# A change to a kernel

A Trainium2 kernel in raw Bass. Each change is traced through the code before it is run; then its result is given, and at the end why.

## The inputs

From the reference program:

~~~python
kernel_name = 'mk_decoder_preln_d1_seqx_r8_2adb53'
~~~

The reference program's inputs, by name, type and shape:

~~~text
x: float32 [32, 64, 512]
ctx_4096: float32 [32, 64, 512]
pos_BxS2: int32 [32, 64]
mask_BxSxS2_ik0: int32 [32, 64, 64]
L0_attn_in_proj_w: float32 [512, 2048]
L0_attn_conv_w: float32 [1024, 4]
L0_attn_conv_b: float32 [1024]
L0_attn_x_proj_w: float32 [64, 1024]
L0_attn_dt_proj_w: float32 [1024, 32]
L0_attn_dt_bias: float32 [1024]
L0_attn_A_log: float32 [1024, 16]
L0_attn_D_param: float32 [1024]
L0_attn_out_proj_w: float32 [512, 1024]
L0_attn_dt_ln_w: float32 [32]
L0_attn_B_ln_w: float32 [16]
L0_attn_C_ln_w: float32 [16]
L0_xattn_Wq: float32 [512, 4096]
L0_xattn_Wk: float32 [512, 1024]
L0_xattn_Wv: float32 [512, 1024]
L0_xattn_Wo: float32 [4096, 512]
L0_ffn_A_w: float32 [512, 512]
L0_ffn_B_w: float32 [512, 512]
L0_ffn_Wq_w: float32 [16, 512]
L0_ffn_keys: float32 [64, 16]
~~~

## The kernel

This version passes the check below. Parts that the changes do not touch are left out, as marked.

~~~python
from contextlib import ExitStack
import numpy as np
import concourse.bass as bass
from concourse import mybir
F32 = mybir.dt.float32
I32 = mybir.dt.int32
U32 = mybir.dt.uint32
BF16 = mybir.dt.bfloat16
ALU = mybir.AluOpType
ACT = mybir.ActivationFunctionType
AX = mybir.AxisListType
P = 128
BATCH, SEQ, E = 32, 64, 512
NTOK = BATCH * SEQ
T = 512
NBLK = NTOK // T
TT = T // P
NB = T // SEQ
KE = E // P
DIN, NS, KC, R = 1024, 16, 4, 32
DT_TILES = DIN // P
SSM = R + 2 * NS
HEADS, KVH, D = 32, 8, 128
PAIRS = HEADS // 2
# ... lines 25 to 28 left out
NCH = 4
# ... lines 30 to 35 left out
        self.sem = ctx.enter_context(nc.semaphore(name))
        self.per = per
    def upto(self, block, index):
        return block * self.per + (index + 1 + LEAD)
class Chain:
    def __init__(self, eng, stage, block):
        self.eng, self.stage, self.block, self.n = eng, stage, block, 0
    def __call__(self, ins):
        ins.then_inc(self.stage.sem, 1)
        self.n += 1
    def wait(self):
        self.eng.wait_ge(self.stage.sem, self.stage.upto(self.block, self.n - 1))
    def end(self):
        assert self.n == self.stage.per, (self.n, self.stage.per)
def build(nc, a, out):
    ctx = ExitStack()
    with ctx:
        def sb(name, shape, dt=F32):
            return ctx.enter_context(nc.sbuf_tensor(name, shape, dt))
# ... lines 55 to 58 left out
        scr = nc.dram_tensor("bc_rows", (NBLK, 2, NS, T), F32, kind="Internal").ap()
        xm = sb("xm", [P, TT, E])
        xr = sb("xr", [P, TT, E])
        xa = sb("xa", [P, TT, E])
        xnT = sb("xnT", [P, KE, T])
        qT = sb("qT", [P, KE, T])
        ctxT = sb("ctxT", [P, KE, T])
# ... lines 66 to 71 stand in the diff
        wa = sb("wa", [P, 2, KE * 2 * P])
        wb = sb("wb", [P, 2, 2 * E])
        wk = sb("wk", [P, KE, D])
        wv = sb("wv", [P, KE, D])
        qp = sb("qp", [P, NB, 2 * SEQ])
        qr = sb("qr", [P, 2, T])
        kT = sb("kT", [P, T])
        kr = sb("kr", [P, T])
# ... lines 80 to 82 left out
        oT = sb("oT", [P, 2, T])
        cosT = sb("cosT", [P, T])
        sinT = sb("sinT", [P, T])
# ... lines 86 to 99 left out
        aneg = sb("aneg", [P, DT_TILES, NS])
# ... lines 101 to 112 left out
        negm = sb("negm", [P, TT])
        gs = sb("gs", [P, TT])
# ... lines 115 to 121 stand in the diff
        rq = kr[0:RD, :]
        rsc = pr[:, :, :].rearrange("p b k -> p (b k)")[:, 0:TT * EXPERTS].rearrange("p (t e) -> p t e", e=EXPERTS)
        gate = pr[:, :, :].rearrange("p b k -> p (b k)")[:, TT * EXPERTS:2 * TT * EXPERTS].rearrange(
# ... lines 125 to 136 stand in the diff
        s_x = sem("x_loaded")
        s_xr = sem("xr_loaded")
# ... lines 139 to 145 left out
        s_wa = [sem(f"wa_loaded{p}") for p in range(2)]
# ... lines 147 to 157 left out
        xnr = stage("xnT_ready", KE)
        inx = stage("in_proj_x", DT_TILES)
# ... lines 160 to 170 left out
        dtv = stage("dt_read", DT_TILES)
# ... lines 172 to 180 left out
        scd = stage("scan_done", NS * NCH)
        hcd = stage("state_times_c", NS * NCH)
        yad = stage("y_added", NS * NCH)
# ... lines 184 to 199 left out
        sd = stage("scores_done", PAIRS)
        srd = stage("scores_read", PAIRS)
        scf = stage("scores_prefilled", PAIRS)
        smx = stage("scores_max", PAIRS)
        exd = stage("exp_done", PAIRS)
        sum_ = stage("exp_summed", PAIRS)
        rcp = stage("sum_inverted", PAIRS)
# ... lines 207 to 226 left out
        zgr = stage("zT_ready", KE)
# ... lines 228 to 231 left out
        inz = stage("in_proj_z", DT_TILES)
        szr = stage("silu_z", DT_TILES)
        yr = stage("y_gated", DT_TILES)
        opd = stage("out_proj", TT)
        x1r = stage("x1_ready", TT)
        ln2 = stage("ln2_variance", 1)
        ln2r = stage("ln2_rstd", 1)
        ln2n = stage("ln2_done", TT)
        ln2t = stage("ln2_transposed", KE)
        qTr = stage("qT_ready", KE)
        ch_m = stage("dve_x1_norm", 2 * TT)
        wad = sem("wa_used")
        wbd = sem("wb_used")
        W_DT, W_KE = DT_TILES // 2, KE // 2
        def wa_base(i):
            if isinstance(i, int) and i == 0:
                return W_DT
            full = PAIRS + 2 * W_DT + W_KE
            return (i - 1) * full + (3 * W_DT - (W_DT if isinstance(i, int) and i == NBLK else 0))
        def wb_base(i):
            return 0 if isinstance(i, int) and i == 0 else (i - 1) * (PAIRS + W_DT + W_KE) + W_DT
        def wa_half(i):
            if isinstance(i, int):
                return wa_base(i) // 2
# ... lines 256 to 265 stand in the diff
        block = ctx.enter_context(nc.Block())
        s_hold = sem("held_on_its_own")
# ... lines 268 to 278 left out
        def steps(eng, one):
            with eng.Fori(0, NS // 2 - 1) as jj:
# ... lines 281 to 285 left out
        def _(eng):
            consts = [(xpw, a["xpw"]), (dtw, a["dtw"]), (rqw, a["rqw"]), (rkw, a["rkw"]), (lnw, a["lnw"]),
                      (cw, a["cw"]), (chan, a["chan"]), (aneg, a["alog"])]
            def load_wa(i, at, src):
                eng.wait_ge(wad, wa_base(i) + at + (LEAD - 1))
                eng.dma_start(wa[:, at % 2, :], src).then_inc(s_wa[at % 2], 16)
            def load_wa_j(i, at, jj, p, src):
                eng.wait_ge(wad, wa_base(i) + jj * 2 + (at + p + LEAD - 1))
                eng.dma_start(wa[:, p, :], src).then_inc(s_wa[p], 16)
            def load_wb(i, at, src):
                eng.wait_ge(wbd, wb_base(i) + at + (LEAD - 1))
                eng.dma_start(wb[:, at % 2, :], src).then_inc(s_wb[at % 2], 16)
            def load_wb_j(i, jj, o, src):
                eng.wait_ge(wbd, wb_base(i) + jj * 2 + (o + LEAD - 1))
# ... lines 300 to 302 left out
            for n in range(W_DT):
                if n >= 2:
                    eng.wait_ge(wad, LEAD + n - 1)
                eng.dma_start(wa[:, n % 2, :], a["wx"][n]).then_inc(s_wa[n % 2], 16)
                if n == 0:
# ... lines 308 to 314 stand in the diff
                    eng.wait_ge(vd.sem, vd.upto(blk, -1))
                    eng.dma_start(ctxT[:, :, :], a["ctx"][blk]).then_inc(s_ctx, 16)
# ... lines 317 to 319 left out
                    eng.wait_ge(srd.sem, srd.upto(blk, -1))
                    for h in range(2):
                        eng.dma_start(mask[h * SEQ:(h + 1) * SEQ, :, :], a["mask"][blk]).then_inc(s_mask, 16)
                    for n in range(2):
                        load_wa(i, n, a["wq"][n])
                    load_wb(i, 0, a["wo"][0])
                if mamba:
                    eng.wait_ge(sstr.sem, sstr.upto(i, 0))
                    eng.dma_start(scr[i].rearrange("c n t -> (c n) t"), ssmT[R:SSM, :]).then_inc(s_bcw, 16)
                    eng.wait_ge(s_bcw, i * 16 + 16)
# ... lines 330 to 336 stand in the diff
                        if not isinstance(i, int) or i > 1:
                            eng.wait_ge(outr.sem, outr.upto(blk, -1))
                        eng.dma_start(xa[:, :, :], xr[:, :, :]).then_inc(s_xa, 16)
                        eng.wait_ge(s_xa, blk * 16 + 16)
                    eng.dma_start(xr[:, :, :], a["x"][i]).then_inc(s_xr, 16)
                elif attn:
                    eng.wait_ge(ln2n.sem, ln2n.upto(blk, TT - 1))
                    eng.wait_ge(outr.sem, outr.upto(blk, -1))
                    eng.dma_start(xa[:, :, :], xr[:, :, :]).then_inc(s_xa, 16)
# ... lines 346 to 355 stand in the diff
                            else:
                                eng.wait_ge(vd.sem, vd.upto(blk, jj))
                                eng.dma_start(wv[:, :, :], a["wv"][jj + 1]).then_inc(s_wv, 16)
                    if attn and not (tail and p == 1):
                        load_wb_j(i, jj, p + 1, a["wo"][jj * 2 + (1 + p)])
                    if mamba and not tail:
                        eng.wait_ge(hcd.sem, hcd.upto(i, NCH * (p + 1) - 1) + jj * (2 * NCH))
                        eng.dma_start(bc[:, p, :, :], scr[i, :, jj * 2 + (2 + p), :].partition_broadcast(P)).then_inc(
# ... lines 364 to 387 stand in the diff
            iterations(eng, one)
            eng.wait_ge(s_out, 16 * NBLK + LEAD)
        @block.gpsimd
        def _(eng):
            lead(eng, ln1r, ssr, ln2r, ln3r, inr)
# ... lines 393 to 398 left out
            G.memset(dA[:, :, :], 0.0).then_inc(s_init, 1)
# ... lines 400 to 406 left out
            def one(i, mamba, attn, nxt):
# ... lines 408 to 416 left out
                def step(jj, p, tail):
                    if not mamba:
                        return
                    for c in range(NCH):
                        if c == 0:
                            eng.wait_ge(s_bc[p], i * (8 * NS) + jj * 16 + 16)
                        if c == 0 and p == 0:
                            eng.wait_ge(ur.sem, ur.upto(i, NCH - 1))
                        eng.wait_ge(yad.sem, yad.upto(i, NCH * (p - 1) + c) + jj * (2 * NCH))
                        G.tensor_tensor(
                            hs[:, c, :].rearrange("p (d t) -> p d t", t=T), u[:, 2 * c:2 * c + 2, :],
                            bc[:, p, 0:1, :].to_broadcast([P, 2, T]), ALU.mult).then_inc(inr.sem, 1)
# ... lines 429 to 438 left out
        def _(eng):
            lead(eng, xnr, cv0, xcr, ssqd, sstr, dtv, spe, spl, dar, rop, qrd, krd, vrdy, scf, exd, ptr, ordy,
                 x3r, rqr, rex, zgr, szr, qTr)
            S = nc.scalar
            eng.wait_ge(s_const, 16 * 8)
            S.activation(aneg[:, :, :], aneg[:, :, :], ACT.Exp).then_inc(s_aneg, 1)
            def evacuate(to, banks, done, ready, b):
                for k in range(KE):
                    eng.wait_ge(done.sem, done.upto(b, k))
                    S.activation(to[:, k, :], banks(k), ACT.Copy).then_inc(ready.sem, 1)
            def convolve(b):
                for s in range(DT_TILES + 1):
                    if s < DT_TILES:
                        eng.wait_ge(inx.sem, inx.upto(b, s))
                        S.activation(xc[:, s, :], acc[:, s % 4, :], ACT.Identity, bias=chan[:, 0, s:s + 1],
                                     scale=cw[:, s, KC - 1:KC]).then_inc(cv0.sem, 1)
                    if s >= 1:
                        eng.wait_ge(cv.sem, cv.upto(b, s - 1))
                        S.activation(xc[:, s - 1, :], xc[:, s - 1, :], ACT.Silu).then_inc(xcr.sem, 1)
            evacuate(xnT, bank, ln1t, xnr, 0)
            convolve(0)
            def one(i, mamba, attn, nxt):
                blk = i - 1
                def swap_q(jj, o):
# ... lines 463 to 465 left out
                    S.activation(qr[64:128, :, :], pq[0:64, :, :], ACT.Copy).then_inc(qrd.sem, 1)
# ... lines 467 to 477 left out
                def prefill(jj, o):
                    eng.wait_ge(exd.sem, exd.upto(blk, o - 1) + jj * 2)
                    S.activation(sc[:, :, :], zeros[:, :].rearrange("p (b k) -> p b k", k=SEQ), ACT.Copy,
                                 bias=MASKED).then_inc(scf.sem, 1)
                def exps(jj, o):
# ... lines 483 to 485 left out
                    ins.then_inc(exd.sem, 1)
# ... lines 487 to 502 left out
                def decay(jj, p, c):
                    if c == 0 and p == 0:
                        eng.wait_ge(ur.sem, ur.upto(i, NCH - 1))
                    eng.wait_ge(scd.sem, scd.upto(i, NCH * p + c - 2) + jj * (2 * NCH))
# ... lines 507 to 513 left out
                def step(jj, p, tail):
                    last = tail and p == 1
                    if mamba:
                        decay(jj, p, 0)
                    if attn:
                        evac_pt(jj, p)
                    if mamba:
                        decay(jj, p, 1)
                    if attn and not last:
                        exps(jj, p + 1)
                    if mamba:
                        decay(jj, p, 2)
                    if attn:
                        evac_o(jj, p)
                    if attn and not tail:
                        swap_q(jj, p + 2)
                        if p == 0:
                            swap_k(jj + 1)
                        else:
                            evac_v(jj + 1)
                        prefill(jj, p + 2)
                    if mamba:
                        decay(jj, p, 3)
# ... lines 537 to 542 left out
                if attn:
                    eng.wait_ge(rot.sem, rot.upto(blk, 0))
                    S.activation(cosT[:, :], pq[:, 0, :], ACT.Copy)
                    S.activation(sinT[:, :], pq[:, 1, :], ACT.Copy).then_inc(rop.sem, 1)
# ... lines 547 to 549 left out
                if mamba:
                    eng.wait_ge(sst.sem, sst.upto(i, 0))
                    S.activation(ssmT[:, :], acc[0:SSM, 1, :], ACT.Copy).then_inc(sstr.sem, 1)
                    for s in range(DT_TILES):
# ... lines 554 to 557 left out
                        S.activation(dt[:, s, :], acc[:, s % 4, :], ACT.Relu,
                                     bias=chan[:, 1, s:s + 1]).then_inc(dtv.sem, 1)
# ... lines 560 to 563 left out
                if mamba:
                    eng.wait_ge(dtv.sem, dtv.upto(i, DT_TILES - 1))
                    for c in range(NCH):
                        S.activation(u[:, 2 * c:2 * c + 2, :], u[:, 2 * c:2 * c + 2, :], ACT.Exp,
                                     scale=-1.0).then_inc(spe.sem, 1)
                    for c in range(NCH):
                        eng.wait_ge(spe.sem, spe.upto(i, c))
                        if c >= 2:
# ... lines 572 to 587 stand in the diff
                    S.activation(rq, pq[0:RD, 0, :], ACT.Copy).then_inc(rqr.sem, 1)
                    eng.wait_ge(rmd.sem, rmd.upto(blk, 0))
                    for t in range(TT):
                        ins = S.activation(gex[:, t, :], pq[:, 1, t * EXPERTS:(t + 1) * EXPERTS], ACT.Exp,
                                           bias=negm[:, t:t + 1])
                    ins.then_inc(rex.sem, 1)
                if nxt:
                    convolve(i + 1)
                if attn:
                    evacuate(zgT, bank, zgt, zgr, blk)
                if mamba:
                    evacuate(qT, lambda k: acc[:, k, :], ln2t, qTr, i)
            iterations(eng, one)
        @block.vector
        def _(eng):
            lead(eng, ln1, ln1n, cv, ssv, ssnd, spd, ur, ch_n, ch_c, ch_f, scd, hcd, yad, pid, qt1, qt2, kt1, kt2, qrdy,
# ... lines 604 to 608 left out
            V.tensor_scalar(aneg[:, :, :], aneg[:, :, :], -1.0, None, ALU.mult).then_inc(s_aneg, 1)
            def norm(ch, x, to, b, variance, rstd, done):
                for t in range(TT):
                    ch(V.bn_stats(stats[:, t, :], x[:, t, :]))
                for t in range(TT):
                    ch.wait()
                    hold(eng)
                    ch(V.bn_aggr(mv[:, t, :], stats[:, t, :]))
                ch.wait()
                V.tensor_scalar(ve[:, 0:TT], mv[:, :, 1], LN_EPS, None, ALU.add).then_inc(variance.sem, 1)
                eng.wait_ge(rstd.sem, rstd.upto(b, 0))
                for t in range(TT):
                    V.tensor_scalar(to[:, t, :], x[:, t, :], mv[:, t, 0:1], rs[:, t:t + 1], ALU.subtract,
                                    ALU.mult).then_inc(done.sem, 1)
# ... lines 623 to 628 left out
            def convolve(b):
                ch = Chain(eng, ch_c, b)
                for s in range(DT_TILES):
                    eng.wait_ge(cv0.sem, cv0.upto(b, s))
                    x3 = acc[:, s % 4, :].rearrange("p (b t) -> p b t", t=SEQ)
                    y3 = xc[:, s, :].rearrange("p (b t) -> p b t", t=SEQ)
                    for d in range(1, KC):
                        ins = V.scalar_tensor_tensor(
                            out=y3[:, :, d:SEQ], in0=x3[:, :, 0:SEQ - d], scalar=cw[:, s, KC - 1 - d:KC - d],
                            in1=y3[:, :, d:SEQ], op0=ALU.mult, op1=ALU.add)
                        if d < KC - 1:
                            ch(ins)
                            ch.wait()
                    ins.then_inc(cv.sem, 1)
                ch.end()
            def ssm_rows(i, ch):
# ... lines 645 to 651 left out
                V.tensor_scalar(ve3[:, :, 1:3], ss[:, :, 1:3], 1.0 / NS, RMS_EPS, ALU.mult,
                                ALU.add).then_inc(ssv.sem, 1)
# ... lines 654 to 659 left out
                for c in range(2):
                    at = R + c * NS
# ... lines 662 to 664 left out
                V.tensor_tensor(ssn[:, :, :], ssn[:, :, :], lnw[:, :].unsqueeze(1).to_broadcast([P, TT, SSM]),
                                ALU.mult).then_inc(ssnd.sem, 1)
            def softplus(i, ch):
                for c in range(NCH):
# ... lines 669 to 672 left out
                    ch(V.tensor_scalar(v, e, 1.0, 1.0, ALU.add, ALU.subtract))
                    eng.wait_ge(spl.sem, spl.upto(i, c))
                    ch(V.scalar_tensor_tensor(out=l, in0=e, scalar=2.0 ** -24, in1=l, op0=ALU.is_gt,
                                              op1=ALU.mult))
# ... lines 677 to 679 left out
                    ch(V.tensor_tensor(l, l, e, ALU.add))
                    ch.wait()
                    V.tensor_tensor(dt[:, two, :], dt[:, two, :], l, ALU.add).then_inc(spd.sem, 1)
                    eng.wait_ge(spd.sem, spd.upto(i, c))
                    ch(V.tensor_tensor(u[:, two, :], dt[:, two, :], xc[:, two, :], ALU.mult))
                    ch.wait()
                    V.tensor_scalar(xc[:, 2 * c, :], xc[:, 2 * c, :], chan[:, 2, 2 * c:2 * c + 1], None, ALU.mult)
                    V.tensor_scalar(xc[:, 2 * c + 1, :], xc[:, 2 * c + 1, :], chan[:, 2, 2 * c + 1:2 * c + 2], None,
# ... lines 688 to 704 stand in the diff
                        V.tensor_tensor(to, x_ps, cos, ALU.mult).then_inc(t1.sem, 1)
                    else:
                        V.scalar_tensor_tensor(out=to, in0=x_ps, scalar=scale, in1=cos, op0=ALU.mult,
                                               op1=ALU.mult).then_inc(t1.sem, 1)
                    V.tensor_tensor(swapped, swapped, sin, ALU.mult).then_inc(t2.sem, 1)
                    eng.wait_ge(t1.sem, at(t1))
                    eng.wait_ge(t2.sem, at(t2))
                    V.tensor_tensor(to, to, swapped, ALU.add).then_inc(ready.sem, 1)
                def rope_q(jj, o):
                    eng.wait_ge(qrd.sem, qrd.upto(blk, o) + jj * 2)
                    eng.wait_ge(sd.sem, sd.upto(blk, o - 1) + jj * 2)
                    def seqs(x):
                        return x.rearrange("p h (b q) -> p h b q", q=SEQ)
                    two = [P, 2, T]
                    rope(seqs(pq[:, :, :]), None, seqs(qr[:, :, :]), qp[:, :, :].rearrange("p b (h q) -> p h b q", h=2),
# ... lines 720 to 722 left out
                def rope_k(g):
                    eng.wait_ge(krd.sem, krd.upto(blk, 0) + g)
# ... lines 725 to 756 stand in the diff
                    cp(V.tensor_scalar(posf[:, 0, :], posi[:, :], 0.0, float(MAXPOS), ALU.is_lt, ALU.mult))
                    cp.wait()
                    cp(V.tensor_tensor(posf[:, 1, :], posi[:, :], posf[:, 0, :], ALU.add))
# ... lines 760 to 762 left out
                    cp.end()
                if mamba:
                    ch = Chain(eng, ch_f, i)
                    ssm_rows(i, ch)
                if attn:
                    eng.wait_ge(s_mask, blk * 32 + 32)
# ... lines 769 to 799 stand in the diff
                    eng.wait_ge(s_xa, blk * 16 + 16)
                    for t in range(TT):
                        V.tensor_tensor(xa[:, t, :], xa[:, t, :], acc[:, t, :], ALU.add).then_inc(x2r.sem, 1)
                    eng.wait_ge(x2r.sem, x2r.upto(blk, TT - 1))
                    norm(ca, xa, xn, blk, ln3, ln3r, ln3n)
# ... lines 805 to 813 stand in the diff
                    for t in range(TT):
# ... lines 815 to 826 left out
                    V.tensor_scalar(negm[:, :], top[:, :, 0], -1.0, None, ALU.mult).then_inc(rmd.sem, 1)
                    eng.wait_ge(rex.sem, rex.upto(blk, 0))
                    for t in range(TT):
                        ca(V.scalar_tensor_tensor(out=gate[:, t, :], in0=rsc[:, t, :], scalar=NEG,
                                                  in1=gex[:, t, :], op0=ALU.is_equal, op1=ALU.mult))
                    ca.wait()
                    ca(V.tensor_reduce(gs[:, :], gate, AX.X, ALU.add))
# ... lines 834 to 836 left out
                    for t in range(TT):
# ... lines 838 to 852 stand in the diff
                        V.tensor_tensor(zg[:, t, :].rearrange("p (e r) -> p e r", r=RANK),
                                        bank(t).rearrange("p (e r) -> p e r", r=RANK),
                                        gate[:, t, :].unsqueeze(2).to_broadcast([P, EXPERTS, RANK]),
                                        ALU.mult).then_inc(zgd.sem, 1)
                if nxt:
                    convolve(i + 1)
                if attn:
                    for t in range(TT):
                        eng.wait_ge(bwd.sem, bwd.upto(blk, t))
                        ins = V.tensor_tensor(xn[:, t, :], xa[:, t, :], bank(t), ALU.add)
                    ins.then_inc(outr.sem, 1)
                    ca.end()
            iterations(eng, one)
        @block.tensor
        def _(eng):
            lead(eng, ln1t, inx, ssd, sst, dtd, rot, ac0, qd, kd, vd, sd, ptd, pvd, wod, ln3t, rqd, rsd, awd, zgt,
                 bwd, inz, opd, ln2t, wad, wbd)
            M = nc.tensor
# ... lines 871 to 873 left out
            def accs(k):
                return acc[:, k, :]
# ... lines 876 to 884 left out
            def project_in(b, loaded, banks, free, done):
                for s in range(DT_TILES):
                    if s % 2 == 0:
                        loaded(s // 2)
                    free(s)
                    for k in range(KE):
                        ins = M.matmul(banks(s % 4), wa4((s // 2) % 2)[:, k, (s % 2) * P:(s % 2 + 1) * P],
                                       xnT[:, k, :], start=(k == 0), stop=(k == KE - 1))
                    ins.then_inc(done.sem, 1)
                    if s % 2 == 1:
                        eng.wait_ge(done.sem, done.upto(b, s))
                        eng.sem_inc(wad, 1)
            def free_conv(b):
                def free(s):
                    if s >= 4:
                        eng.wait_ge(cv.sem, cv.upto(b, s - 4))
                return free
            turn(xn1, bank, ln1n, ln1t, 0)
            eng.wait_ge(xnr.sem, xnr.upto(0, KE - 1))
# ... lines 904 to 910 stand in the diff
                def use_wb(at):
                    eng.wait_ge(s_wb[at % 2], (wb_half(i) + (at // 2 + 1)) * 16)
                def wb2(p):
# ... lines 914 to 920 stand in the diff
                                           start=(k == 0), stop=(k == KE - 1))
# ... lines 922 to 925 left out
                def project_k(g):
                    eng.wait_ge(s_wk, blk * (16 * KVH) + g * 16 + 16)
                    for k in range(KE):
                        ins = M.matmul(pk[:, 0, :], wk[:, k, :], ctxT[:, k, :], start=(k == 0),
# ... lines 930 to 938 left out
                def scores(jj, o):
# ... lines 940 to 944 left out
                    ins.then_inc(sd.sem, 1)
# ... lines 946 to 970 left out
                def free_wb(jj, o):
                    eng.wait_ge(wod.sem, wod.upto(blk, o) + jj * 2)
                    eng.sem_inc(wbd, 1)
                def step(jj, p, tail, first=False):
                    last = tail and p == 1
                    turn_probs(jj, p, last)
                    if not first:
                        project_o(jj, p - 1, 0, False)
                    if not last:
                        scores(jj, p + 1)
                    if not first:
                        project_o(jj, p - 1, 1, False)
                    values(jj, p)
                    if not first:
                        free_wb(jj, p - 1)
                    if not tail:
                        eng.wait_ge(srd.sem, srd.upto(blk, p + 1) + jj * 2)
                        project_q(jj, p + 2)
                        eng.wait_ge(ordy.sem, ordy.upto(blk, p) + jj * 2)
                        if p == 0:
                            project_k(jj + 1)
                        else:
                            project_v(jj + 1)
                        free_wa(jj, p + 2)
                    if last:
                        project_o(jj, p, 0, True)
                        project_o(jj, p, 1, True)
                        free_wb(jj, p)
# ... lines 999 to 1022 left out
                if mamba:
                    eng.wait_ge(ssnd.sem, ssnd.upto(i, 0))
                    hold(eng)
                    for t in range(TT):
                        ins = M.transpose(acc[0:SSM, 1, t * P:(t + 1) * P], ssn[:, t, :], ident[:, :])
                    ins.then_inc(sst.sem, 1)
                    eng.wait_ge(sstr.sem, sstr.upto(i, 0))
                    for s in range(DT_TILES):
                        if s >= 4:
                            eng.wait_ge(dtv.sem, dtv.upto(i, s - 4))
                        M.matmul(acc[:, s % 4, :], dtw[:, s * P:(s + 1) * P], ssmT[0:R, :], start=True,
                                 stop=True).then_inc(dtd.sem, 1)
                if attn:
                    scores(0, 0)
# ... lines 1037 to 1047 stand in the diff
                        step(jj, 1, False)
                    step(NS // 2 - 1, 0, True)
                    step(NS // 2 - 1, 1, True)
# ... lines 1051 to 1071 stand in the diff
                                       stop=(k == KE - 1))
                    ins.then_inc(rqd.sem, 1)
                    eng.wait_ge(rqr.sem, rqr.upto(blk, 0))
                    for t in range(TT):
# ... lines 1076 to 1093 stand in the diff
                        if k % 2 == 0:
                            use_wa(at_a + k // 2)
                        for t in range(TT):
                            ins = M.matmul(bank(t), x3T[:, k, t * P:(t + 1) * P],
                                           wb2_of_wa(k // 2)[:, k % 2, :], start=(k == 0), stop=(k == KE - 1))
                            if k == KE - 1:
# ... lines 1100 to 1113 stand in the diff
                            ins = M.matmul(bank(t), zgT[:, k, t * P:(t + 1) * P], wb2(k // 2)[:, k % 2, :],
                                           start=(k == 0), stop=(k == KE - 1))
                            if k == KE - 1:
                                ins.then_inc(bwd.sem, 1)
                        if k % 2 == 1:
                            eng.drain().then_inc(wbd, 1)
# ... lines 1120 to 1127 stand in the diff
            iterations(eng, one)
_KC = np.ascontiguousarray
# ... lines 1130 to 1175 left out
~~~

## The check

Each version is built for the chip and then run in the instruction-level simulator with its race detector on. The run must end, and the outputs must be finite and agree with the reference within bounds. A version can fail by a data race, a semaphore race, a deadlock, NaN or inf, wrong values, a read of memory that it has not written, or a refusal by the build. The simulator fills memory that was never written with NaN and refuses most reads of bytes that still belong to an earlier tile. The race detector takes semaphore waits and drains, with what follows from them, as order. Queue order serves between TensorE's matmuls and transposes, except in the row-tile case below; on another engine it does not order a compute instruction's write after an earlier compute instruction's read, whatever the distance. It also counts as data races, when nothing orders them, two engines on one PSUM bank and 32-partition quadrant, reads included; two matmuls from different row tiles of one tiling mode into one bank and quadrant; and two Pool instructions in which different Q7 cores both read or both write the same 16 partitions, the cores being counted from each operand's start partition. A wait on an engine's compute instruction covers its earlier compute instructions. Most reads of SBUF or PSUM bytes last written under another tensor's name are refused, padding included.

## Change 1, to the kernel above

~~~diff
--- before.py
+++ after.py
@@ -66,6 +66,7 @@
         xc = sb("xc", [P, DT_TILES, T])
         dt = sb("dt", [P, DT_TILES, T])
         u = sb("u", [P, DT_TILES, T])
+        sz = sb("sz", [P, KE, T])
         bc = sb("bc", [P, 2, 2, T])
         dA = sb("dA", [P, 2, CW])
         hs = sb("hs", [P, NCH, CW])
@@ -115,7 +116,6 @@
         xn = dt[:, 0:TT, :]
         h2 = hs[:, :, :].rearrange("p c w -> p (c w)").rearrange("p (t e) -> p t e", e=E)
         xn1, xn2 = h2[:, 0:TT, :], h2[:, TT:2 * TT, :]
-        qp2 = qp[:, :, :].rearrange("p b c -> p (b c)").rearrange("p (h t) -> p h t", h=2)
         x3T = u[:, 0:KE, :]
         zgT = u[:, KE:2 * KE, :]
         zg = dt[:, TT:2 * TT, :]
@@ -125,12 +125,13 @@
             "p (t e) -> p t e", e=EXPERTS)
         gex = kT[:, 0:TT * EXPERTS].rearrange("p (t e) -> p t e", e=EXPERTS)
         tab = oT[:, :, :].rearrange("p h t -> p (h t)").rearrange("p (t c) -> p t c", c=2 * D)
-        sz = qp2
         acc = pb("acc", [P, TT, 512])
         pq = pb("pq", [P, 2, 512])
         pk = pb("pk", [P, 2, 512])
         def bank(n):
             return pq[:, n, :] if n < 2 else pk[:, n - 2, :]
+        def silu_z(s):
+            return sz[:, s, :] if s < 4 else xnT[:, s - 4, :]
         def stage(name, per):
             return Stage(nc, ctx, name, per)
         s_const = sem("const_loaded")
@@ -256,10 +257,9 @@
             return (i - 1) * ((PAIRS + 2 * W_DT + W_KE) // 2) + 3 * W_DT // 2
         def wb_half(i):
             return wb_base(i) // 2 if isinstance(i, int) else (i - 1) * ((PAIRS + W_DT + W_KE) // 2) + W_DT // 2
-        def wa_places(mamba, attn):
-            at_z = PAIRS if attn else 0
-            at_a = at_z + (W_DT if mamba else 0)
-            return at_z, at_a, at_a + (W_KE if attn else 0)
+        def wa_places(mamba, attn, nxt):
+            at_x = (PAIRS if attn else 0) + (W_DT if mamba else 0)
+            return (2 if attn else 0), at_x, at_x + (W_DT if nxt else 0)
         def wb_places(mamba, attn):
             at_o = PAIRS if attn else 0
             return at_o, at_o + (W_DT if mamba else 0)
@@ -308,7 +308,7 @@
                     for dst, src in consts:
                         eng.dma_start(dst[...], src).then_inc(s_const, 16)
             def one(i, mamba, attn, nxt):
-                at_z, at_a, at_x = wa_places(mamba, attn)
+                at_z, at_x, at_a = wa_places(mamba, attn, nxt)
                 at_o, at_b = wb_places(mamba, attn)
                 blk = i - 1
                 if attn:
@@ -330,7 +330,8 @@
                     for n in range(2):
                         eng.wait_ge(hcd.sem, hcd.upto(i, -1))
                         eng.dma_start(bc[:, n, :, :], scr[i, :, n, :].partition_broadcast(P)).then_inc(s_bc[n], 16)
-                if mamba:
+                    for n in range(2):
+                        load_wa(i, at_z + n, a["wz"][n])
                     if attn:
                         eng.wait_ge(ln2n.sem, ln2n.upto(blk, TT - 1))
                         hold(eng)
@@ -346,10 +347,14 @@
                 if nxt:
                     eng.wait_ge(ln1n.sem, ln1n.upto(i, TT - 1))
                     eng.dma_start(xm[:, :, :], a["x"][i + 1]).then_inc(s_x, 16)
+                if mamba:
+                    for n in range(2, W_DT):
+                        load_wa(i, at_z + n, a["wz"][n])
+                z_uses = W_DT if mamba else 0
                 def step(jj, p, tail):
                     if attn:
                         if not tail:
-                            load_wa_j(i, 2, jj, p, a["wq"][jj * 2 + (2 + p)])
+                            load_wa_j(i, z_uses + 2, jj, p, a["wq"][jj * 2 + (2 + p)])
                             if p == 0:
                                 eng.wait_ge(kd.sem, kd.upto(blk, jj))
                                 eng.dma_start(wk[:, :, :], a["wk"][jj + 1]).then_inc(s_wk, 16)
@@ -364,24 +369,16 @@
                             s_bc[p], 16)
                 steps(eng, step)
                 if mamba:
-                    for n in range(2):
-                        load_wa(i, at_z + n, a["wz"][n])
-                    for n in range(2):
+                    for n in range(W_DT):
                         load_wb(i, at_o + n, a["ow"][n])
-                    for n in range(2, W_DT):
-                        load_wa(i, at_z + n, a["wz"][n])
-                if attn:
-                    for n in range(W_KE):
-                        load_wa(i, at_a + n, a["aw"][n])
-                if mamba:
-                    for n in range(2, W_DT):
-                        load_wb(i, at_o + n, a["ow"][n])
-                if attn:
-                    for n in range(W_KE):
-                        load_wb(i, at_b + n, a["bw"][n])
                 if nxt:
                     for n in range(W_DT):
                         load_wa(i, at_x + n, a["wx"][n])
+                if attn:
+                    for n in range(W_KE):
+                        load_wa(i, at_a + n, a["aw"][n])
+                    for n in range(W_KE):
+                        load_wb(i, at_b + n, a["bw"][n])
                 if attn:
                     eng.wait_ge(outr.sem, outr.upto(blk, 0))
                     eng.dma_start(out[blk], xn).then_inc(s_out, 16)
@@ -572,16 +569,15 @@
                             eng.wait_ge(spd.sem, spd.upto(i, c - 2))
                         S.activation(hs[:, c % 2, :], u[:, 2 * c:2 * c + 2, :].rearrange("p d t -> p (d t)"),
                                      ACT.Ln, bias=1.0).then_inc(spl.sem, 1)
+                    eng.wait_ge(yr.sem, yr.upto(i, -1))
+                    for s in range(DT_TILES):
+                        eng.wait_ge(inz.sem, inz.upto(i, s if s < 4 else DT_TILES - 1))
+                        S.activation(silu_z(s), acc[:, s % 4, :], ACT.Silu).then_inc(szr.sem, 1)
                 steps(eng, step)
-                if mamba:
-                    for s in range(DT_TILES):
-                        eng.wait_ge(inz.sem, inz.upto(i, s))
-                        if s >= 2:
-                            eng.wait_ge(yr.sem, yr.upto(i, s - 2))
-                        S.activation(sz[:, s % 2, :], bank(s % 4), ACT.Silu).then_inc(szr.sem, 1)
                 if attn:
                     evacuate(x3T, lambda k: acc[:, k, :], ln3t, x3r, blk)
                 if nxt:
+                    eng.wait_ge(yr.sem, yr.upto(i, DT_TILES - 1))
                     evacuate(xnT, bank, ln1t, xnr, i + 1)
                 if attn:
                     eng.wait_ge(rqd.sem, rqd.upto(blk, 0))
@@ -688,17 +684,18 @@
                                     ALU.mult).then_inc(ur.sem, 1)
             def scan(i, jj, p, c):
                 at = jj * (2 * NCH)
-                h = hs[:, c, :]
                 eng.wait_ge(inr.sem, inr.upto(i, NCH * p + c) + at)
                 eng.wait_ge(dar.sem, dar.upto(i, NCH * p + c) + at)
-                V.tensor_tensor_scan(out=h, data0=dA[:, c % 2, :], data1=h, initial=0.0, op0=ALU.mult,
-                                     op1=ALU.add).then_inc(scd.sem, 1)
-                eng.wait_ge(scd.sem, scd.upto(i, NCH * p + c) + at)
-                h3 = h.rearrange("p (d t) -> p d t", t=T)
+                V.tensor_tensor_scan(out=hs[:, c, :], data0=dA[:, c % 2, :], data1=hs[:, c, :], initial=0.0,
+                                     op0=ALU.mult, op1=ALU.add).then_inc(scd.sem, 1)
+            def times_c(i, jj, p, c):
+                eng.wait_ge(scd.sem, scd.upto(i, NCH * p + c) + jj * (2 * NCH))
+                h3 = hs[:, c, :].rearrange("p (d t) -> p d t", t=T)
                 V.tensor_tensor(h3, h3, bc[:, p, 1:2, :].to_broadcast([P, 2, T]), ALU.mult).then_inc(hcd.sem, 1)
-                eng.wait_ge(hcd.sem, hcd.upto(i, NCH * p + c) + at)
-                V.tensor_tensor(xc[:, 2 * c:2 * c + 2, :], xc[:, 2 * c:2 * c + 2, :], h3,
-                                ALU.add).then_inc(yad.sem, 1)
+            def add_y(i, jj, p, c):
+                eng.wait_ge(hcd.sem, hcd.upto(i, NCH * p + c) + jj * (2 * NCH))
+                V.tensor_tensor(xc[:, 2 * c:2 * c + 2, :], xc[:, 2 * c:2 * c + 2, :],
+                                hs[:, c, :].rearrange("p (d t) -> p d t", t=T), ALU.add).then_inc(yad.sem, 1)
             def attention_of(blk):
                 def rope(x_ps, scale, swapped, to, cos, sin, t1, t2, ready, at):
                     if scale is None:
@@ -725,32 +722,31 @@
                     eng.wait_ge(sd.sem, sd.upto(blk, -1) + g * 2)
                     rope(pk[:, 0, :], float(D) ** -0.5, kr[:, :], kT[:, :], cosT[:, :], sinT[:, :], kt1, kt2, krdy,
                          lambda s: s.upto(blk, 0) + g)
-                def softmax_in(jj, o):
-                    def at(s):
-                        return s.upto(blk, o) + jj * 2
-                    eng.wait_ge(sd.sem, at(sd))
-                    eng.wait_ge(scf.sem, at(scf))
+                def mask_scores(jj, o):
+                    eng.wait_ge(sd.sem, sd.upto(blk, o) + jj * 2)
+                    eng.wait_ge(scf.sem, scf.upto(blk, o) + jj * 2)
                     hold(eng)
                     V.copy_predicated(sc[:, :, :], mask[:, :, :],
                                       pq[:, 0, :].rearrange("p (b k) -> p b k", k=SEQ)).then_inc(srd.sem, 1)
-                    eng.wait_ge(srd.sem, at(srd))
+                def max_scores(jj, o):
+                    eng.wait_ge(srd.sem, srd.upto(blk, o) + jj * 2)
                     V.tensor_reduce(mx[:, :], sc[:, :, :], AX.X, ALU.max, negate=True).then_inc(smx.sem, 1)
-                def softmax_out(jj, o):
-                    def at(s):
-                        return s.upto(blk, o) + jj * 2
-                    eng.wait_ge(exd.sem, at(exd))
+                def sum_exps(jj, o):
+                    eng.wait_ge(exd.sem, exd.upto(blk, o) + jj * 2)
                     V.tensor_reduce(sm[:, :], pr[:, :, :], AX.X, ALU.add).then_inc(sum_.sem, 1)
-                    eng.wait_ge(sum_.sem, at(sum_))
+                def invert_sum(jj, o):
+                    eng.wait_ge(sum_.sem, sum_.upto(blk, o) + jj * 2)
                     V.reciprocal(sm[:, :], sm[:, :]).then_inc(rcp.sem, 1)
-                    eng.wait_ge(rcp.sem, at(rcp))
+                def probs(jj, o):
+                    eng.wait_ge(rcp.sem, rcp.upto(blk, o) + jj * 2)
                     V.tensor_tensor(pr[:, :, :], pr[:, :, :], sm[:, :].unsqueeze(2).to_broadcast([P, NB, SEQ]),
                                     ALU.mult).then_inc(prdy.sem, 1)
-                return rope_q, rope_k, softmax_in, softmax_out
+                return rope_q, rope_k, mask_scores, max_scores, sum_exps, invert_sum, probs
             norm_in(0)
             convolve(0)
             def one(i, mamba, attn, nxt):
                 blk = i - 1
-                rope_q, rope_k, softmax_in, softmax_out = attention_of(blk)
+                rope_q, rope_k, mask_scores, max_scores, sum_exps, invert_sum, probs = attention_of(blk)
                 if attn:
                     cp = Chain(eng, ch_p, blk)
                     eng.wait_ge(s_pos, blk * 16 + 16)
@@ -769,31 +765,52 @@
                     eng.wait_ge(rop.sem, rop.upto(blk, 0))
                     rope_k(0)
                     rope_q(0, 0)
-                    softmax_in(0, 0)
-                    softmax_out(0, 0)
+                    for part in (mask_scores, max_scores, sum_exps, invert_sum, probs):
+                        part(0, 0)
                     rope_q(0, 1)
                 if mamba:
                     softplus(i, ch)
                     ch.end()
                 def step(jj, p, tail):
-                    last = tail and p == 1
+                    soft = attn and not (tail and p == 1)
                     if mamba:
                         scan(i, jj, p, 0)
-                    if attn and not last:
-                        softmax_in(jj, p + 1)
+                        scan(i, jj, p, 1)
+                        times_c(i, jj, p, 0)
+                    if soft:
+                        mask_scores(jj, p + 1)
                     if mamba:
-                        scan(i, jj, p, 1)
-                    if attn and not last:
-                        softmax_out(jj, p + 1)
+                        times_c(i, jj, p, 1)
+                    if soft:
+                        max_scores(jj, p + 1)
                     if mamba:
+                        add_y(i, jj, p, 0)
+                        add_y(i, jj, p, 1)
                         scan(i, jj, p, 2)
+                        scan(i, jj, p, 3)
+                    if soft:
+                        sum_exps(jj, p + 1)
+                    if mamba:
+                        times_c(i, jj, p, 2)
+                    if soft:
+                        invert_sum(jj, p + 1)
+                    if mamba:
+                        times_c(i, jj, p, 3)
+                    if soft:
+                        probs(jj, p + 1)
                     if attn and not tail:
                         rope_q(jj, p + 2)
                         if p == 0:
                             rope_k(jj + 1)
                     if mamba:
-                        scan(i, jj, p, 3)
+                        add_y(i, jj, p, 2)
+                        add_y(i, jj, p, 3)
                 steps(eng, step)
+                if mamba:
+                    eng.wait_ge(yad.sem, yad.upto(i, NS * NCH - 1))
+                    eng.wait_ge(szr.sem, szr.upto(i, DT_TILES - 1))
+                    for s in range(DT_TILES):
+                        V.tensor_tensor(xc[:, s, :], xc[:, s, :], silu_z(s), ALU.mult).then_inc(yr.sem, 1)
                 if attn:
                     ca = Chain(eng, ch_a, blk)
                     eng.wait_ge(wod.sem, wod.upto(blk, PAIRS - 1))
@@ -805,9 +822,14 @@
                 if nxt:
                     norm_in(i + 1)
                 if mamba:
-                    for s in range(DT_TILES):
-                        eng.wait_ge(szr.sem, szr.upto(i, s))
-                        V.tensor_tensor(xc[:, s, :], xc[:, s, :], sz[:, s % 2, :], ALU.mult).then_inc(yr.sem, 1)
+                    cm = Chain(eng, ch_m, i)
+                    eng.wait_ge(s_xr, i * 16 + 16)
+                    for t in range(TT):
+                        eng.wait_ge(opd.sem, opd.upto(i, t))
+                        V.tensor_tensor(xr[:, t, :], xr[:, t, :], bank(t), ALU.add).then_inc(x1r.sem, 1)
+                    eng.wait_ge(x1r.sem, x1r.upto(i, TT - 1))
+                    norm(cm, xr, xn2, i, ln2, ln2r, ln2n)
+                    cm.end()
                 if attn:
                     eng.wait_ge(rsd.sem, rsd.upto(blk, 0))
                     hold(eng)
@@ -838,15 +860,6 @@
                         ca(V.tensor_scalar(gate[:, t, :], gate[:, t, :], gs[:, t:t + 1], SCALING, ALU.mult,
                                            ALU.mult))
                     ca.wait()
-                if mamba:
-                    cm = Chain(eng, ch_m, i)
-                    eng.wait_ge(s_xr, i * 16 + 16)
-                    for t in range(TT):
-                        eng.wait_ge(opd.sem, opd.upto(i, t))
-                        V.tensor_tensor(xr[:, t, :], xr[:, t, :], acc[:, t, :], ALU.add).then_inc(x1r.sem, 1)
-                    eng.wait_ge(x1r.sem, x1r.upto(i, TT - 1))
-                    norm(cm, xr, xn2, i, ln2, ln2r, ln2n)
-                    cm.end()
                 if attn:
                     for t in range(TT):
                         eng.wait_ge(awd.sem, awd.upto(blk, t))
@@ -904,7 +917,7 @@
             project_in(0, lambda n: eng.wait_ge(s_wa[n % 2], 16 * (n // 2 + 1)), accs, free_conv(0), inx)
             def one(i, mamba, attn, nxt):
                 blk = i - 1
-                at_z, at_a, at_x = wa_places(mamba, attn)
+                at_z, at_x, at_a = wa_places(mamba, attn, nxt)
                 at_o, at_b = wb_places(mamba, attn)
                 def use_wa(at):
                     eng.wait_ge(s_wa[at % 2], (wa_half(i) + (at // 2 + 1)) * 16)
@@ -914,7 +927,8 @@
                     return wb[:, p, :].rearrange("p (h c) -> p h c", h=2)
                 def project_q(jj, o):
                     p = o % 2
-                    eng.wait_ge(s_wa[p], (wa_half(i) + (o // 2 + 1) + jj) * 16)
+                    z_loads = W_DT // 2 if mamba and o >= 2 else 0
+                    eng.wait_ge(s_wa[p], (wa_half(i) + (o // 2 + 1 + z_loads) + jj) * 16)
                     for h in range(2):
                         for k in range(KE):
                             ins = M.matmul(pq[:, h, :], wa4(p)[:, k, h * P:(h + 1) * P], qT[:, k, :],
@@ -1037,11 +1051,18 @@
                     eng.wait_ge(srd.sem, srd.upto(blk, 0))
                     project_q(0, 1)
                     free_wa(0, 1)
+                if mamba:
+                    eng.wait_ge(dtv.sem, dtv.upto(i, DT_TILES - 1))
+                    def free_z(s):
+                        if s >= 4:
+                            eng.wait_ge(szr.sem, szr.upto(i, s - 4))
+                    project_in(i, lambda n: use_wa(at_z + n), accs, free_z, inz)
+                if attn:
+                    step(0, 0, False, first=True)
                     if mamba:
-                        eng.wait_ge(dtv.sem, dtv.upto(i, DT_TILES - 1))
+                        eng.wait_ge(szr.sem, szr.upto(i, DT_TILES - 1))
                     for t in range(TT):
                         M.matmul(acc[:, t, :], zeros[:, 0:P], zeros[:, :], start=True, stop=False)
-                    step(0, 0, False, first=True)
                     step(0, 1, False)
                     with eng.Fori(1, NS // 2 - 1) as jj:
                         step(jj, 0, False)
@@ -1051,21 +1072,25 @@
                 if mamba:
                     if attn:
                         eng.wait_ge(ordy.sem, ordy.upto(blk, PAIRS - 1))
-                    def free_z(s):
-                        if s >= 4:
-                            eng.wait_ge(szr.sem, szr.upto(i, s - 4))
-                    project_in(i, lambda n: use_wa(at_z + n), bank, free_z, inz)
+                    for s in range(DT_TILES):
+                        eng.wait_ge(yr.sem, yr.upto(i, s))
+                        if s % 2 == 0:
+                            use_wb(at_o + s // 2)
+                        for t in range(TT):
+                            ins = M.matmul(bank(t), xc[:, s, t * P:(t + 1) * P], wb2((s // 2) % 2)[:, s % 2, :],
+                                           start=(s == 0), stop=(s == DT_TILES - 1))
+                            if s == DT_TILES - 1:
+                                ins.then_inc(opd.sem, 1)
+                        if s % 2 == 1:
+                            eng.drain().then_inc(wbd, 1)
                 if attn:
                     turn(xn, accs, ln3n, ln3t, blk)
+                if mamba:
+                    eng.wait_ge(x1r.sem, x1r.upto(i, TT - 1))
                 if nxt:
-                    if mamba:
-                        eng.wait_ge(szr.sem, szr.upto(i, DT_TILES - 1))
                     turn(xn1, bank, ln1n, ln1t, i + 1)
-                if attn:
-                    if nxt:
-                        eng.wait_ge(xnr.sem, xnr.upto(i + 1, KE - 1))
-                    elif mamba:
-                        eng.wait_ge(szr.sem, szr.upto(i, DT_TILES - 1))
+                    eng.wait_ge(xnr.sem, xnr.upto(i + 1, KE - 1))
+                if attn:
                     eng.wait_ge(x3r.sem, x3r.upto(blk, KE - 1))
                     for k in range(KE):
                         ins = M.matmul(pq[0:RD, 0, :], rqw[:, k, :], x3T[:, k, :], start=(k == 0),
@@ -1076,18 +1101,10 @@
                         ins = M.matmul(pq[:, 1, t * EXPERTS:(t + 1) * EXPERTS], rq[:, t * P:(t + 1) * P],
                                        rkw[:, :], start=True, stop=True)
                     ins.then_inc(rsd.sem, 1)
-                if mamba:
-                    for s in range(DT_TILES):
-                        eng.wait_ge(yr.sem, yr.upto(i, s))
-                        if s % 2 == 0:
-                            use_wb(at_o + s // 2)
-                        for t in range(TT):
-                            ins = M.matmul(acc[:, t, :], xc[:, s, t * P:(t + 1) * P], wb2((s // 2) % 2)[:, s % 2, :],
-                                           start=(s == 0), stop=(s == DT_TILES - 1))
-                            if s == DT_TILES - 1:
-                                ins.then_inc(opd.sem, 1)
-                        if s % 2 == 1:
-                            eng.drain().then_inc(wbd, 1)
+                if nxt:
+                    if not attn:
+                        eng.wait_ge(szr.sem, szr.upto(i, DT_TILES - 1))
+                    project_in(i + 1, lambda n: use_wa(at_x + n), accs, free_conv(i + 1), inx)
                 if attn:
                     eng.wait_ge(rex.sem, rex.upto(blk, 0))
                     for k in range(KE):
@@ -1100,14 +1117,9 @@
                                 ins.then_inc(awd.sem, 1)
                         if k % 2 == 1:
                             eng.drain().then_inc(wad, 1)
-                if nxt:
-                    eng.wait_ge(x1r.sem, x1r.upto(i, TT - 1))
-                    eng.wait_ge(xnr.sem, xnr.upto(i + 1, KE - 1))
-                    project_in(i + 1, lambda n: use_wa(at_x + n), accs, free_conv(i + 1), inx)
-                if attn:
                     turn(zg, bank, zgd, zgt, blk)
+                    eng.wait_ge(zgr.sem, zgr.upto(blk, KE - 1))
                     for k in range(KE):
-                        eng.wait_ge(zgr.sem, zgr.upto(blk, KE - 1)) if k == 0 else None
                         if k % 2 == 0:
                             use_wb(at_b + k // 2)
                         for t in range(TT):
@@ -1120,8 +1132,6 @@
                 if mamba:
                     if nxt:
                         eng.wait_ge(cv.sem, cv.upto(i + 1, DT_TILES - 1))
-                    else:
-                        eng.wait_ge(x1r.sem, x1r.upto(i, TT - 1))
                     turn(xn2, accs, ln2n, ln2t, i)
             def wb2_of_wa(p):
                 return wa[:, p, :].rearrange("p (h c) -> p h c", h=2)
~~~

### Trace

1. Hunks in diff order.
 - `sz` becomes its own SBUF tensor [P, KE, T] fp32 (4 × 512 × 4 = 8 KiB per partition). The alias `qp2` goes. `silu_z(s)` names `sz` for s < 4 and `xnT` for s ≥ 4.
 - `wa_places` gives the order q0, q1, z (4), q2..q15, x (4), aw (2).
 - Sync queue: z0 and z1 before the xa/xr copies, z2 and z3 before the steps; then ow, x, aw, bw.
 - ScalarE: the eight Silu instructions move before `steps` and read `acc`; a `yr` wait goes before the `xnT` evacuation.
 - VectorE: `scan` is split into `scan`, `times_c`, `add_y`; the softmax is split in five; the `yr` products move just after the steps; x1 and ln2 move before the router and read `bank(t)`.
 - TensorE: the z projection goes before the steps, into `acc`; out_proj goes right after the steps, into `bank`; `project_in(i + 1)` goes before the `aw` matmuls.

2. Do the `wa` slots and counts still agree? At i=1, `wa_base` = 3·4 = 12 and `wa_half` = 6. `at_z` = 2, `at_x` = 16 + 4 = 20, `at_a` = 24, all even, so parity p = n % 2 holds. Slot 0 receives q0, z0, z2, q2. `project_q(0, 2)` waits for (6 + 2 + 1... ) with o//2 + 1 = 2 and `z_loads` = 2, so half + 4 loads, and q2 is the fourth in slot 0. At i=0, `at_z` = 0 and `at_x` = 4 on base 4, giving 12 in all. At i=4 `at_a` = 16. Consumption on TensorE is q0, q1, z, q2.., x, aw, the load order. The counts agree.

3. Is the z projection safe on `xnT` and `acc`? `dtv.upto(i, DT_TILES - 1)` is waited before it, so the dt banks are drained. Banks are reused after `szr.upto(i, s - 4)`. Silu s ≥ 4 overwrites `xnT`, which TensorE reads for z; `inz.upto(i, s if s < 4 else DT_TILES - 1)` makes it wait for all eight. TensorE's s=7 needs only szr(3), so there is no cycle. `sz` is rewritten after `yr.upto(i, -1)`, the previous block's readers. The zero fill of `acc` follows `szr.upto(i, DT_TILES - 1)`, and `step(0, 0, ..., first=True)` skips `project_o`.

4. Does the reordered VectorE step block against ScalarE? `scan(.., 3)` now precedes `sum_exps`, `probs` and `rope_q(jj, p + 2)`. It needs `decay(jj, p, 3)`, which follows `exps(p + 1)`, `evac_o(p)`, `swap_q(p + 2)`, `swap_k` or `evac_v`, and `prefill(p + 2)`. `exps(p + 1)` needs the maximum, issued earlier in the step; `project_q(p + 2)` waits for `srd(p + 1)`, issued by `mask_scores` earlier; `prefill` waits for `exd(p + 1)`, ScalarE's own. The waits printed do not reach back to a later VectorE instruction; the first lines of `swap_q` and `exps` are left out.

5. Are the hs and xc dependencies kept by the split? `times_c` waits `scd`, `add_y` waits `hcd`, and each counter rises in order 0, 1, 2, 3. Pool's next product waits `yad.upto(i, NCH * (p - 1) + c)`, and `scan` waits `inr`, which also orders the next `add_y` on the same `xc` pair behind the last one. The sync reload of `bc` waits for the last `hcd` of its step. These accesses are ordered.

6. Out_proj in `bank`: at i=1 TensorE waits `ordy.upto(blk, PAIRS - 1)`, then `yr`, then fills four banks; VectorE reads them after `opd`, and `turn(xn1, bank, ...)` comes after `x1r.upto(i, TT - 1)`. ScalarE rewrites `xnT` only after `yr.upto(i, DT_TILES - 1)`. The norms on VectorE keep the order ln3, ln1, ln2, so Pool's rstd work is met in the same order. ow2 on the sync queue waits for ow0's drain, which comes from out_proj itself. Nothing blocks here.

7. At i=0 (`mamba` and `nxt`, no attention), TensorE runs out_proj, waits x1r, turns xn1, waits `xnr` and `szr`, and runs `project_in(1)`. VectorE has no `awd` wait at i=0 and goes straight to `convolve(1)`. `free_conv` is met for s = 4..7, so block 0 finishes.

8. At i=1 `attn` and `nxt` both hold. After the router, TensorE's new order is:
 `project_in(i + 1, lambda n: use_wa(at_x + n), accs, free_conv(i + 1), inx)`
 and only then `eng.wait_ge(rex.sem, ...)` and the `aw` matmuls, whose last ones carry `awd`. Question: who supplies `cv` for s = 4? `free_conv(2)` waits `cv.sem >= cv.upto(2, 0)` = 2·8 + 1 + LEAD = 17 + LEAD. After convolve(0) and convolve(1) the counter stands at 16 + LEAD.

9. The increment comes from VectorE's `convolve(i + 1)`: `ins.then_inc(cv.sem, 1)`. In VectorE's `one`, after the router, stands
 `for t in range(TT): eng.wait_ge(awd.sem, awd.upto(blk, t))` with the `zg` products, and after it the untouched `if nxt: convolve(i + 1)`. So VectorE has to pass `awd.upto(0, 0)` before any `cv` of block 2 can rise.

10. Can `awd` rise earlier by some other path? Its printed increment is on the `aw` matmuls at `k == KE - 1`, on the TensorE queue, behind `project_in(2)`. TensorE stands at s=4 waiting for `cv`; VectorE stands at the first `awd`. ScalarE's `convolve(2)` gives `cv0` for s=0 and then waits on `cv` too, so it does not help. In the version before, the `aw` matmuls stood ahead of `project_in(i + 1)`, which is why VectorE's order closed there. The sync queue gets stuck as well: aw0 needs x2's slot count, and s=5 never runs.

11. Does some register-loop or last-trip form avoid it? The trip i=1 is met on any schedule, since i=1 has attention of block 0 and a next block 2 (NBLK = 4). Only `attn` without `nxt` or the reverse is free of the cycle.

12. Space: growth is 8 KiB and several tensor lines are left out, so the total cannot be formed; the verdict does not rest on it. `sz` is fully written by Silu s = 0..3 before VectorE reads it behind `szr.upto(i, DT_TILES - 1)`.

13. Weighing: the slot counts, the z banks, and the split scan close. The cycle of steps 8 to 10 is certain on every schedule at block i=1: TensorE waits for `cv` from VectorE, and VectorE waits for `awd` from TensorE's later matmuls. No earlier failure was found in block 0 or in the steps of block 1. The forecast is a deadlock.

Verdict before the run: it deadlocks (chance of passing: 3 in 100).

### Result

The version deadlocked.

~~~text
DeadlockException: Deadlock detected!
simulate(): machine quiescent with 39 timeline(s) still parked — deadlock:
  core 0 I-1836: parked on SemWait { wait: SyncWait { sync_type: semaphore, id: 128, ant_name: Some("conv_done"), wait_mode: sem_ge_reg, wait_value: None, wait_reg: Some("Activation_tmp_1827") }, receive_overhead_ns: 8 }
  core 0 I-3589: parked on SemWait { wait: SyncWait { sync_type: semaphore, id: 191, ant_name: Some("a_proj"), wait_mode: sem_ge_reg, wait_value: None, wait_reg: Some("DVE_tmp_3586") }, receive_overhead_ns: 7 }
  core 0 I-385: parked on SemWait { wait: SyncWait { sync_type: semaphore, id: 210, ant_name: Some("wa_used"), wait_mode: sem_ge_reg, wait_value: None, wait_reg: Some("SP_tmp_382") }, receive_overhead_ns: 0 }
  core 0 I-5517: parked on SemWait { wait: SyncWait { sync_type: semaphore, id: 128, ant_name: Some("conv_done"), wait_mode: sem_ge_reg, wait_value: None, wait_reg: Some("PE_tmp_5514") }, receive_overhead_ns: 29 }
[cut]
~~~

## Trying a fix

Steps 8 to 10 found it: TensorE and ScalarE are parked on `conv_done` (`cv`), VectorE on `a_proj` (`awd`), SP on `wa_used`. The repair can let VectorE supply `cv` before it waits on `awd`; moving `convolve(i + 1)` keeps TensorE's new order.

~~~diff
--- before.py
+++ after.py
@@ -861,4 +861,6 @@
                                            ALU.mult))
                     ca.wait()
+                if nxt:
+                    convolve(i + 1)
                 if attn:
                     for t in range(TT):
@@ -868,6 +870,4 @@
                                         gate[:, t, :].unsqueeze(2).to_broadcast([P, EXPERTS, RANK]),
                                         ALU.mult).then_inc(zgd.sem, 1)
-                if nxt:
-                    convolve(i + 1)
                 if attn:
                     for t in range(TT):
~~~

After the move, VectorE and ScalarE both run `convolve(i + 1)` after the router, which supplies every `cv` that `project_in(i + 1)` needs; `aw` then runs and `awd` releases the `zg` products. The convolution uses `acc` and `xc`, while those products use `bank`, `gate` and `zg`, so no printed access collides. Counts and space stay equal. The remaining risk is a race or wrong value in the reordered blocks, which the deadlock would have hidden. Chance of passing: 80 in 100.

The patched version passed the check.

The run confirms that moving `convolve(i + 1)` ahead of the `awd` loop ends the deadlock and that no race or wrong value was hidden behind it; the patched version was not run on a chip. That `conv_done` is `cv` and `a_proj` is `awd` rests on left-out lines. The patch cures the fault. VectorE's `zg` products now wait behind the convolution. Moving TensorE's `aw` matmuls back would undo part of the change.

## Why change 1 failed

The deciding rule comes from the code: each engine meets its waits in queue order, so two engines deadlock when each needed increment lies behind the other's wait. In the kernel before the change the `aw` matmuls stood ahead of `project_in(i + 1)`, and that protected VectorE's order. The Trainium skill, on debugging hangs, lists unsatisfiable semaphore waits as a cause, so a chip would hang too (not run).

The trace in hindsight. Steps 8 to 10 decided it. In the sync queue, `aw0` is use 24 of its block and needs use 22 (x2), which is released only after s=5. One clause of step 10 is wrong: ScalarE's `convolve(2)` gives `cv0` for s=0 and s=1 before it first waits on `cv`, because at s=1 the activation of tile 1 stands ahead of that wait. The cycle is the same, since VectorE has not reached `convolve(2)`.

Recounted: 17 + LEAD against 16 + LEAD; `at_x` = 20 and `at_a` = 24 at i=1; `z_loads` = 2. Step 4 left open the first lines of `swap_q` and `exps`, and step 12 the space total. The failing version was built, and the patched version keeps the new step order and `sz` and passes, so both close as far as the simulator goes. Step 6's remark on Pool's rstd order rests on left-out lines.

To carry over. When a change reorders two jobs on one engine, find the engine that serves both and compare its own order for them: a job that needs mid-way releases, as `project_in` does through `free_conv` after four banks, must not stand ahead of work that the releasing engine waits for first.
